# A change to a kernel

A Trainium2 kernel in raw Bass. Each change is traced through the code before it is run; then its result is given, and at the end why.

## The inputs

From the reference program:

~~~python
kernel_name = 'mk_decoder_preln_d2_seqx_r4_d0ef1d'
~~~

The reference program's inputs, by name, type and shape:

~~~text
x: float32 [16, 128, 256]
ctx_1024: float32 [16, 128, 256]
L0_attn_qkv_weight: float32 [768, 256]
L0_attn_proj_weight: float32 [256, 256]
L0_attn_proj_bias: float32 [256]
L0_xattn_Wq: float32 [256, 256]
L0_xattn_bq: float32 [256]
L0_xattn_Wk: float32 [256, 256]
L0_xattn_bk: float32 [256]
L0_xattn_Wv: float32 [256, 256]
L0_xattn_bv: float32 [256]
L0_xattn_Wo: float32 [256, 256]
L0_xattn_bo: float32 [256]
L0_ffn_router_w: float32 [8, 256]
L0_ffn_w1: float32 [8, 1024, 256]
L0_ffn_b1: float32 [8, 1024]
L0_ffn_w2: float32 [8, 256, 1024]
L0_ffn_b2: float32 [8, 256]
L1_attn_w_attn: float32 [256, 768]
L1_attn_b_attn: float32 [768]
L1_attn_w_proj: float32 [256, 256]
L1_attn_b_proj: float32 [256]
L1_xattn_Wq: float32 [256, 256]
L1_xattn_bq: float32 [256]
L1_xattn_Wk: float32 [256, 256]
L1_xattn_bk: float32 [256]
L1_xattn_Wv: float32 [256, 256]
L1_xattn_bv: float32 [256]
L1_xattn_Wo: float32 [256, 256]
L1_xattn_bo: float32 [256]
L1_ffn_classifier_weight: float32 [40, 256]
L1_ffn_e_score_correction_bias: float32 [40]
L1_ffn_gate_up_proj: float32 [40, 256, 256]
L1_ffn_down_proj: float32 [32, 256, 128]
~~~

## The kernel

This version passes the check below. Parts that the changes do not touch are left out, as marked.

~~~python
from contextlib import ExitStack
import concourse.bass as bass
from concourse import mybir
P = 128
NT = 16
TG = 4
NG = NT // TG
GT = TG * P
C = 256
KC = C // P
LN_EPS = 1e-5
LIN_EPS = 1e-15
# ... lines 13 to 17 left out
AX = mybir.AxisListType
def named_semaphores(ctx, nc, prefix, names):
    sems = {n: nc.alloc_semaphore(f"{prefix}_{n}") for n in names.split()}
    def give_back():
        nc.clear_and_free_semaphores(list(sems.values()))
        nc.all_engine_barrier()
    ctx.callback(give_back)
    return sems
# ... lines 26 to 29 left out
def tile_of(buf, i, t):
    return buf[:, bass.ds(i * TG + t, 1), :].rearrange("p a c -> p (a c)")
NORM_SEMS = "stats moments eps rstd normed biased"
# ... lines 33 to 44 left out
        dve.tensor_scalar(B["xn"][:, t, :], tile_of(xs, i, t), B["mv"][:, t, 0:1], B["rs"][:, t:t + 1],
                          ALU.subtract, ALU.mult).then_inc(S["normed"], 1)
def norm_pool(pool, S, B, K, i):
    pool.wait_ge(S["moments"], i * TG + TG)
    pool.tensor_tensor(B["ve"][:], B["mv"][:, :, 1], K["eps4"][:], ALU.add).then_inc(S["eps"], 1)
    pool.wait_ge(S["eps"], i + 1)
    pool.tensor_tensor(B["rs"][:], B["ve"][:], K["half4"][:], ALU.pow).then_inc(S["rstd"], 1)
def bias_pool(pool, S, xs, bias, i):
    for t in range(TG):
        pool.wait_ge(S["normed"], i * TG + t + 1)
        pool.tensor_tensor(tile_of(xs, i, t), tile_of(xs, i, t), bias[:], ALU.add).then_inc(S["biased"], 1)
def linear_attention(nc, K, xs, W, M, share):
    HD = 8
# ... lines 58 to 65 left out
        B = norm_buffers(sb, "n")
        xnT = sb("xnT", [P, KC, GT])
# ... lines 68 to 74 left out
        yT = sb("yT", [P, 2, KC, P])
        mx = [pb(f"mx{b}", [P, 512]) for b in range(2)]
        vk = [pb(f"vk{b}", [P, KC, 256]) for b in range(2)]
        pn = [pb(f"pn{b}", [P, KC, P + CH]) for b in range(2)]
        py = pb("py", [P, 512])
        po = pb("po", [P, 512])
        S = named_semaphores(ctx, nc, "la", NORM_SEMS + " ones full emptied vk masked nd den_eps den_inv y_ready turned yT out added")
        USES, PRE = 2 + 4 + 4, 4
        block = ctx.enter_context(nc.Block())
        head_of = K["heads8"][:].rearrange("p (b e) -> p b e", e=HD)[:, :, 0]
        def bodies(eng, body):
            with eng.Fori(0, NG - 1) as i:
                body(i, False)
            body(NG - 1, True)
        @block.sync
        def _(sp):
            split_load(sp, M)
            with sp.Fori(0, NG) as i:
                pieces_load(sp, M, i, *share)
            sp.wait_ge(M["s"]["cleared"], 16)
# ... lines 95 to 104 left out
            def body(i, last):
                pieces_split(pool, M, i, share, range(EARLY))
                if not last:
                    norm_pool(pool, S, B, K, i + 1)
                    bias_pool(pool, S, xs, W["bp"], i + 1)
                pieces_split(pool, M, i, share, range(EARLY, share[1]))
# ... lines 111 to 143 left out
                        dve.tensor_tensor(tile_of(xs, i, t), tile_of(xs, i, t), po[:, 0:C], ALU.add).then_inc(S["added"], 1)
# ... lines 145 to 150 left out
            def turned(i, n, t):
                act.wait_ge(S["full"], i * USES + n + 1)
                act.activation(xnT[:, :, t * P:(t + 1) * P], mx[t % 2][:, 0:C].rearrange("p (a b) -> p a b", a=KC),
                               ACT.Copy).then_inc(S["emptied"], 1)
# ... lines 155 to 180 left out
            def turn(i, n, t):
                pe.wait_ge(S["normed"], (i * TG + t + 1) if n < PRE else (i + 1) * TG + t + 1)
                if n >= 2:
                    pe.wait_ge(S["emptied"], i * USES + n - 1)
                for c in range(KC):
                    op = pe.transpose(mx[t % 2][:, c * P:(c + 1) * P], B["xn"][:, t, c * P:(c + 1) * P], K["ident"][:])
                op.then_inc(S["full"], 1)
# ... lines 188 to 242 left out
def softmax_attention(nc, K, xs, W, pre, ctx_dram=None, causal=False, M=None, share=None):
    NH, HD = 16, 16
# ... lines 245 to 247 left out
    with ExitStack() as ctx:
        def sb(n, s, d=F32):
            return ctx.enter_context(nc.sbuf_tensor(f"{pre}_{n}", s, d))
        def pb(n, s, d=F32):
            return ctx.enter_context(nc.psum_tensor(f"{pre}_{n}", s, d))
        B = norm_buffers(sb, "n")
        xnT = sb("xnT", [P, KC, GT])
        cT = sb("cT", [P, KC, GT]) if ctx_dram is not None else xnT
# ... lines 256 to 260 left out
        nm = sb("nm", [P, 2, 4])
        z = sb("z", [P, 2, 4])
        rz = sb("rz", [P, 2, 4])
        bq = sb("bq", [P, KC])
        yT = sb("yT", [P, KC, P])
        mx = [pb(f"mx{b}", [P, 512]) for b in range(2)]
        sc = [pb(f"sc{b}", [P, 4, P]) for b in range(2)]
        tp = [pb(f"tp{b}", [P, 4, P]) for b in range(2)]
        py = [pb(f"py{b}", [P, KC, P]) for b in range(2)]
        S = named_semaphores(ctx, nc, pre, NORM_SEMS + " zeros bq ctx_in full by_act by_dve scored maxed exped summed zinv scaled"
                  " pt_full pt pv yT")
# ... lines 272 to 276 left out
        block = ctx.enter_context(nc.Block())
# ... lines 278 to 296 left out
        def bodies(eng, body):
            with eng.Fori(0, NG - 1) as i:
                body(i, False)
            body(NG - 1, True)
# ... lines 301 to 315 left out
        def _(pool):
# ... lines 317 to 320 left out
            def body(i, last):
                if M is not None:
                    pieces_split(pool, M, i, share, range(share[1] // 4 * 2))
                if not last:
                    norm_pool(pool, S, B, K, i + 1)
                    bias_pool(pool, S, xs, W["bo"], i + 1)
                if M is not None:
                    pieces_split(pool, M, i, share, range(share[1] // 4 * 2, share[1]))
# ... lines 329 to 334 left out
        def _(dve):
# ... lines 336 to 339 left out
            def body(i, last):
# ... lines 341 to 358 left out
                        dve.tensor_reduce(nm[:, u % 2, :], sc[u % 2][:], AX.X, ALU.max, negate=True).then_inc(S["maxed"], 1)
# ... lines 360 to 362 left out
                        dve.tensor_reduce(z[:, u % 2, :], p[:, u % 2], AX.X, ALU.add).then_inc(S["summed"], 1)
# ... lines 364 to 374 left out
        def _(act):
# ... lines 376 to 378 left out
            def turned(t, mxb):
                act.activation(xnT[:, :, t * P:(t + 1) * P], mxb[:, 0:C].rearrange("p (a b) -> p a b", a=KC),
                               ACT.Copy).then_inc(S["by_act"], 1)
            for t in range(TG):
                act.wait_ge(S["full"], t + 1)
                turned(t, mx[t % 2])
            def body(i, last):
                for c in range(KC):
                    wait_full(act, i, f"q{c}", last)
                    act.activation(qT[:, c, :], bank(f"q{c}", last)[:], ACT.Identity, bias=bq[:, c:c + 1],
                                   scale=HD ** -0.5).then_inc(S["by_act"], 1)
                for s in range(UN + 4):
                    if s < UN:
                        u = s
                        act.wait_ge(S["maxed"], i * UN + u + 1)
# ... lines 394 to 398 left out
                    if 0 <= s - 2 < UN:
# ... lines 400 to 403 left out
                        act.activation(pT[:, u % 2], tp[u % 2][:], ACT.Copy).then_inc(S["pt"], 1)
                    if s >= 7 and (s - 7) % 4 == 0:
                        t = (s - 7) // 4
                        act.wait_ge(S["pv"], i * UN + 4 * t + 4)
                        act.activation(yT[:], py[t % 2][:], ACT.Copy).then_inc(S["yT"], 1)
# ... lines 409 to 414 left out
        def _(pe):
            pe.wait_ge(K["s"]["weights"], 16 * K["n_weights"])
            pe.wait_ge(K["s"]["consts"], K["n_consts"])
            pe.wait_ge(S["zeros"], 1)
            def turn(i, t, mxb):
                pe.wait_ge(S["normed"], i * TG + t + 1)
                for c in range(KC):
                    op = pe.transpose(mxb[:, c * P:(c + 1) * P], B["xn"][:, t, c * P:(c + 1) * P], K["ident"][:])
                op.then_inc(S["full"], 1)
# ... lines 424 to 427 left out
            def body(i, last):
                pe.wait_ge(S["by_act"], i * NA + TG)
                for what, src in (("wq", xnT), ("wk", cT)):
                    if what == "wk" and ctx_dram is not None:
                        pe.wait_ge(S["ctx_in"], i * 16 + 16)
                    for c in range(KC):
# ... lines 434 to 438 left out
                        op.then_inc(S["full"], 1)
                for t in range(TG):
# ... lines 441 to 444 left out
                    op.then_inc(S["full"], 1)
                def project(t):
                    pe.wait_ge(S["yT"], i * TG + t + 1)
                    wait_bank(pe, i, f"p{t}", last)
                    for kc in range(KC):
                        op = pe.matmul(bank(f"p{t}", last)[:, 0:C], yT[:, kc, :], W["wo"][:, kc, :],
                                       start=(kc == 0), stop=(kc == KC - 1))
                    op.then_inc(S["full"], 1)
                for s in range(UN + 6):
                    if s < UN:
# ... lines 455 to 467 left out
                        op.then_inc(S["scored"], 1)
                    if 0 <= s - 2 < UN:
# ... lines 470 to 473 left out
                        for j in range(4):
                            op = pe.transpose(tp[u % 2][:, j, :], p[:, u % 2, j, :], K["ident"][:])
                        op.then_inc(S["pt_full"], 1)
                    if 0 <= s - 3 < UN:
# ... lines 478 to 480 left out
                        if b == 0 and t >= 2:
                            pe.wait_ge(S["yT"], i * TG + t - 1)
                        for j, h in enumerate(heads(u)):
                            op = pe.matmul(py[t % 2][32 * b:32 * b + 32, j // 2, :], vp[:, t, h, :], pT[:, u % 2, j, :],
                                           start=(j % 2 == 0), stop=(j % 2 == 1), tile_position=(0, 32 * b))
                        op.then_inc(S["pv"], 1)
                    if s >= 8 and (s - 8) % 4 == 0 and (s - 8) // 4 < TG:
                        project((s - 8) // 4)
                    if s in TURN_AT and not last:
                        t = TURN_AT.index(s)
                        wait_bank(pe, i, f"T{t}", last)
                        turn(i + 1, t, bank(f"T{t}", last))
# ... lines 493 to 499 stand in the diff
        def pb(n, s, d=F32):
            return ctx.enter_context(nc.psum_tensor("ha_" + n, s, d))
        B = norm_buffers(sb, "n")
        xnT = sb("xnT", [P, KC, GT])
        cT = sb("cT", [P, KC, GT])
        q = sb("q", [P, 2, NH, HD])
        k = sb("k", [P, 2, NH, HD])
        vT = sb("vT", [P, 2, HD, NH])
        qk = sb("qk", [P, NH, NH, HD])
        wv = sb("wv", [P, NH, HD, NH])
        sc = sb("sc", [P, 2, NH, NH])
        sh = sb("sh", [P, 2, NH, NH])
        w = sb("w", [P, 2, NH, NH])
        nm = sb("nm", [P, 2, NH])
        z = sb("z", [P, 2, NH])
        rz = sb("rz", [P, 2, NH])
        o = sb("o", [P, 2, NH, HD])
        y = sb("y", [P, 2, C])
        yT = sb("yT", [P, 2, KC, P])
        mx = [pb(f"mx{b}", [P, 512]) for b in range(2)]
        pq = [pb(f"pq{b}", [P, 512]) for b in range(2)]
# ... lines 521 to 529 stand in the diff
                                     k[:, b].unsqueeze(1).to_broadcast([P, n, NH, HD]), ALU.mult)
        def wv_product(eng, b, lo, hi):
# ... lines 532 to 676 stand in the diff
                k2=sb("k2", [P, NT, NE]), key=sb("key", [P, NT, NE]), p8=sb("p8", [P, NT, 8]), eq=sb("eq", [P, NT, NE]),
                eq2=sb("eq2", [P, NT, NE]),
                past=sb("past", [1, 64, NE]), owner=sb("owner", [1, 64]),
                before=pb("before", [P, NT * NE]), per_tile=pb("per_tile", [P, NT * NE]))
def plan_vector(dve, S, L, K, M, NE):
    n = [0]
    def link(op):
        n[0] += 1
        op.then_inc(S["plan"], 1)
        dve.wait_ge(S["plan"], n[0])
    def over_tiles(ap):
        return ap.unsqueeze(1).to_broadcast([P, NT, NE])
# ... lines 689 to 691 left out
    for t in range(1, NT):
        link(dve.tensor_tensor(L["pre"][:, t, :], L["pre"][:, t - 1, :], per_tile[:, t - 1, :], ALU.add))
    link(dve.tensor_tensor(L["cnt"][:], L["pre"][:, NT - 1, :], per_tile[:, NT - 1, :], ALU.add))
    link(dve.tensor_tensor(L["more"][:], L["cnt"][:].unsqueeze(2).to_broadcast([P, NE, NT]),
                           K["steps"][:, 0:NT].unsqueeze(1).to_broadcast([P, NE, NT]), ALU.is_gt))
    link(dve.tensor_reduce(L["nb"][:], L["more"][:], AX.X, ALU.add))
    src, dst = L["nb"], L["e0"]
    d = 1
    while d < NE:
        dve.tensor_copy(dst[:, 0:d], src[:, 0:d])
        link(dve.tensor_tensor(dst[:, d:], src[:, d:], src[:, 0:NE - d], ALU.add))
        src, dst = dst, (L["e1"] if dst is L["e0"] else L["e0"])
# ... lines 704 to 725 left out
def split_load(sp, M):
    s = M["s"]
    sp.wait_ge(s["zeroed"], 1)
    sp.dma_start(M["sent"].rearrange("(b p) c -> p b c", p=P),
                 M["zero"][:].unsqueeze(1).to_broadcast([P, M["NB"], C])).then_inc(s["cleared"], 16)
    sp.dma_start(M["b1"][:], M["b1_dram"].rearrange("e p j -> p e j")).then_inc(s["b1"], 16)
def pieces_load(sp, M, i, first, n):
    for q in range(n):
        at = i * n + (first + q)
        sp.wait_ge(M["s"]["w_lo"], at + 1)
        sp.dma_start(M["stage"][:, q % 2, :], M["pieces"][bass.ds(at, 1)].rearrange("a p n -> p (a n)")).then_inc(M["w_in"][q % 2], 16)
# ... lines 737 to 740 left out
        pool.tensor_tensor(M["junk"][:, k:k + 1], M["zero"][:, 0:1], M["zero"][:, 1:2], ALU.add)
# ... lines 742 to 752 left out
def route(nc, K, xs, R, pre, NE, TOP, NR, M):
    NS = 8 - TOP
    l0 = NE == NR
    with ExitStack() as ctx:
        def sb(n, s, d=F32):
            return ctx.enter_context(nc.sbuf_tensor(f"{pre}_{n}", s, d))
        def pb(n, s, d=F32):
            return ctx.enter_context(nc.psum_tensor(f"{pre}_{n}", s, d))
        B = norm_buffers(sb, "n")
        xnT = sb("xnT", [P, KC, GT])
        nm = sb("nm", [P, TG])
        sh = sb("sh", [P, TG, NE])
        ex = sb("ex", [P, TG, NE])
        z = sb("z", [P, TG])
        rz = sb("rz", [P, TG])
# ... lines 768 to 777 left out
        mx = [pb(f"mx{b}", [P, 512]) for b in range(2)]
# ... lines 779 to 784 left out
        S = named_semaphores(ctx, nc, pre, NORM_SEMS + " consts full emptied logits shifted exped chain topped marked weighed cw_turned"
                  " cwT bias added counted plan placed scattered")
        block = ctx.enter_context(nc.Block())
# ... lines 788 to 825 left out
                dve.tensor_tensor(sh[:], lg[:], nm[:].unsqueeze(2).to_broadcast([P, TG, NE]), ALU.add).then_inc(S["shifted"], 1)
# ... lines 827 to 855 left out
                        dve.tensor_tensor(tile_of(xs, i, t), tile_of(xs, i, t), pbias[t % 2][:, 0:C], ALU.add).then_inc(S["added"], 1)
# ... lines 857 to 862 left out
                        dve.scalar_tensor_tensor(out=tile_of(xs, i, t), in0=B["xn"][:, t, :], scalar=zs[:, t:t + 1],
                                                 in1=tile_of(xs, i, t), op0=ALU.mult, op1=ALU.add).then_inc(S["added"], 1)
# ... lines 865 to 868 left out
        def _(act):
            with act.Fori(0, NG) as i:
                for t in range(TG):
                    act.wait_ge(S["full"], i * TG + t + 1)
                    src = mx[t % 2][:, 0:C].rearrange("p (a b) -> p a b", a=KC)
                    act.activation(xnT[:, :, t * P:(t + 1) * P], src, ACT.Copy)
                    if l0:
                        op = act.activation(tile_of(M["xn"], i, t), B["xn"][:, t, :], ACT.Copy)
# ... lines 877 to 917 left out
def gelu_blocks(nc, K, M, NE, H):
# ... lines 919 to 924 left out
    with ExitStack() as ctx:
        def sb(n, s, d=F32):
            return ctx.enter_context(nc.sbuf_tensor("gb_" + n, s, d))
# ... lines 928 to 937 left out
        W = {w: M[w][:].rearrange("p (h q) n -> p h (q n)", q=4) for w in ("wh", "wl")}
        px = [pb(f"px{b}", [P, 512]) for b in range(2)]
        ph = [pb(f"ph{b}", [P, UC, P]) for b in range(4)]
        py = [pb(f"py{b}", [P, 512]) for b in range(2)]
        S = named_semaphores(ctx, nc, "gb", "rows0 rows1 rows2 rows3 turned xhi xlo hid biased hi lo used y_out"
                             " stored0 stored1 stored2 stored3")
        rows = [S[f"rows{b}"] for b in range(BB)]
        stored = [S[f"stored{b}"] for b in range(BB)]
        block = ctx.enter_context(nc.Block())
        LAST = NB // BB - 1
        def bodies(eng, body):
            with eng.Fori(0, LAST) as i:
                body(i, False)
            body(LAST, True)
# ... lines 952 to 970 left out
        def _(pool):
            pool.sem_inc(S["biased"], 4)
            pool.sem_inc(S["lo"], 2)
            pool.sem_inc(S["used"], 4)
            pool.sem_inc(S["y_out"], 2)
            for m in range(BB):
                pool.sem_inc(stored[m], 16)
# ... lines 978 to 987 left out
                dve.tensor_tensor(hb[:, u % 2], ph[u % 4][:], b1, ALU.add).then_inc(S["biased"], 1)
# ... lines 989 to 1022 left out
            def body(i, last):
                for m in range(BB):
                    if m + 1 < BB or not last:
                        for k in range(UB):
                            gelu(i, (m + 1) * UB + k)
                            if k == 0 and (m + 3 < BB or not last):
                                high_x(i, m + 3)
                    out_rows(i, m)
# ... lines 1031 to 1039 left out
            def turn(i, m):
                pe.wait_ge(rows[m % BB], (i + m // BB) * 16 + 16)
                if m >= 2:
                    pe.wait_ge(S["xlo"], i * BB + m - 1)
                for c in range(KC):
                    op = pe.transpose(px[m % 2][:, c * P:(c + 1) * P], xr[:, m % BB, c * P:(c + 1) * P], K["ident"][:])
                op.then_inc(S["turned"], 1)
# ... lines 1047 to 1089 left out
def combine(nc, K, xs, M, loads, loaded):
# ... lines 1091 to 1093 left out
        S = named_semaphores(ctx, nc, "cb", "got0 got1 got2 got3 sum")
        arrived = [S[f"got{g}"] for g in range(NG)]
        block = ctx.enter_context(nc.Block())
        @block.sync
        def _(sp):
            for dst, src in loads:
                sp.dma_start(dst[:], src).then_inc(loaded, 16)
        @block.gpsimd
        def _(pool):
            for t in range(NT):
                for c in range(TOP):
                    pool.indirect_dma_start(out=got[:, t, c, :], out_offset=None, in_=M["back"],
                                            in_offset=bass.IndirectOffsetOnAxis(ap=M["place"][:, t, c:c + 1], axis=0),
                                            bounds_check=M["NB"] * P - 1, oob_is_err=False).then_inc(arrived[t // TG], 16)
        @block.vector
        def _(dve):
            for g in range(NG):
                dve.wait_ge(arrived[g], 16 * TG * TOP)
                for c in range(TOP):
                    if c:
                        dve.wait_ge(S["sum"], (g * TOP + c) * TG)
                    for t in range(g * TG, g * TG + TG):
                        dve.scalar_tensor_tensor(out=xs[:, t, :], in0=got[:, t, c, :], scalar=M["pw"][:, t, c:c + 1], in1=xs[:, t, :],
                                                 op0=ALU.mult, op1=ALU.add).then_inc(S["sum"], 1)
def silu_experts(nc, K, xs, M, w_dram, NR, I):
# ... lines 1119 to 1122 left out
    with ExitStack() as ctx:
        def sb(n, s, d=F32):
            return ctx.enter_context(nc.sbuf_tensor("se_" + n, s, d))
        def pb(n, s, d=F32):
            return ctx.enter_context(nc.psum_tensor("se_" + n, s, d))
# ... lines 1128 to 1137 left out
        py = [[pb(f"py{s}{b}", [P, 2, C]) for b in range(2)] for s in range(2)]
        S = named_semaphores(ctx, nc, "se", "w_in0 w_in1 w_in2 w_in3 w_hi w_lo picked gu silu prod hi lo used y_taken")
        w_in = [S["w_in0"], S["w_in1"], S["w_in2"], S["w_in3"]]
        SPLIT_AT = 0
        block = ctx.enter_context(nc.Block())
# ... lines 1143 to 1145 left out
        def _(sp):
            for p in range(EB):
                sp.dma_start(stage[:, p, :], w_dram[p]).then_inc(w_in[p], 16)
            with sp.Fori(1, NR // EB) as i:
                for p in range(EB):
                    sp.wait_ge(S["w_hi"], (i - 1) * EB + p + 1)
                    sp.wait_ge(S["w_lo"], (i - 1) * EB + p + 1)
                    sp.dma_start(stage[:, p, :], w_dram[bass.ds(i * EB + p, 1)].rearrange("a p n -> p (a n)")).then_inc(w_in[p], 16)
        NBODY = NR // EB
        def bodies(eng, body):
            with eng.Fori(0, NBODY - 1) as i:
                body(i, False)
            body(NBODY - 1, True)
        @block.scalar
        def _(act):
# ... lines 1161 to 1171 left out
            def body(i, last):
                for u in range(NU):
                    if u + 1 < NU or not last:
                        silu(i, u + 1)
                    high_h(i, u)
                    p = u // NG + 1
                    if u % NG == SPLIT_AT and (p < EB or not last):
                        split(i, p)
# ... lines 1180 to 1184 left out
        def _(dve):
            dve.sem_inc(S["y_taken"], 2)
            dve.sem_inc(S["prod"], 2)
            dve.sem_inc(S["used"], NHB)
# ... lines 1189 to 1207 left out
            def body(i, last):
# ... lines 1209 to 1222 left out
        def _(pe):
# ... lines 1224 to 1236 left out
            def second(i, u):
# ... lines 1238 to 1244 left out
                op.then_inc(S["used"], 1)
            def body(i, last):
                for u in range(NU):
                    if u + NL < NU or not last:
                        first(i, u + NL)
                    second(i, u)
# ... lines 1251 to 1253 left out
NE0, TOP0, H0 = 8, 2, 1024
NE1, NR1, TOP1, I1 = 40, 32, 6, 128
SCALE1 = 2.5
IN_LINEAR = 6
def sparse_buffers(ctx, nc, NE, H, TOP, pieces, b1_dram):
    NB = NT * TOP + NE
    ROWS = NB * P
    def sb(n, s, d=F32):
        return ctx.enter_context(nc.sbuf_tensor(f"sp_{n}", s, d))
    s = named_semaphores(ctx, nc, "sp", "zeroed cleared b1 w_in0 w_in1 w_hi w_lo")
# ... lines 1264 to 1269 left out
def mixture_buffers(ctx, nc, pre, NE):
    def sb(n, s, d=F32):
        return ctx.enter_context(nc.sbuf_tensor(f"{pre}_{n}", s, d))
    return dict(xh=sb("xh", [P, KC, NT * P], BF16), xl=sb("xl", [P, KC, NT * P], BF16), rw=sb("rw", [P, NT, NE]))
def decoder(nc, A, out):
    with ExitStack() as ctx:
        def sb(n, s, d=F32):
            return ctx.enter_context(nc.sbuf_tensor(n, s, d))
        xs = sb("xs", [P, NT, C])
        K = {"s": named_semaphores(ctx, nc, "g", "x weights consts zeroed stored")}
        K["ident"] = sb("ident", [P, P])
        K["identb"] = sb("identb", [P, P], BF16)
        K["causal"] = sb("causal", [P, 4, P], BF16)
# ... lines 1283 to 1290 left out
        M0 = dict(place=sb("place", [P, NT, 8], mybir.dt.int32), pw=sb("pw", [P, NT, TOP0]), rw=sb("rw0", [P, NT, NE0]),
                  sel=sb("sel", [P, NT, NE0], BF16))
        loads, later = [], []
# ... lines 1294 to 1302 left out
        WX = {k: square("L0_xattn_W" + k[1]) for k in ("wq", "wk", "wv", "wo")}
        WX.update(bq=column("L0_xattn_bq", KC), bk=column("L0_xattn_bk", KC), bv=spread("L0_xattn_bv"), bo=spread("L0_xattn_bo"))
        R0 = dict(w=square("L0_ffn_router_w", NE0), b2=sb("b2_0", [NE0, C]))
# ... lines 1306 to 1310 left out
        WA = dict(qkv=square("L0_attn_qkv_weight", 3 * C), wp=square("L0_attn_proj_weight"), bp=spread("L0_attn_proj_bias"))
        K["n_weights"] = len(loads)
        K["n_consts"] = 11
        with nc.sbuf_tensor("steps_i", [P, NT], mybir.dt.int32) as steps, \
                nc.sbuf_tensor("blocks_i", [1, NT * TOP0 + NE0], mybir.dt.int32) as blocks, nc.Block() as block:
            @block.sync
            def _(sp):
                for g in range(NG):
                    sp.dma_start(xs[:, g * TG:(g + 1) * TG, :],
                                 A["x"][g * TG:(g + 1) * TG].rearrange("b t c -> t b c")).then_inc(K["s"]["x"], 16)
                for dst, src in loads:
                    sp.dma_start(dst[:], src).then_inc(K["s"]["weights"], 16)
            @block.gpsimd
            def _(pool):
# ... lines 1325 to 1327 left out
                pool.memset(K["ident"][:], 0.0).then_inc(s["zeroed"], 1)
                pool.memset(K["identb"][:], 0.0).then_inc(s["zeroed"], 1)
                pool.memset(K["causal"][:], 0.0).then_inc(s["zeroed"], 1)
# ... lines 1331 to 1334 left out
                pool.iota(steps[:], pattern=[[P, NT]], base=0, channel_multiplier=0).then_inc(s["consts"], 1)
                pool.iota(blocks[:], pattern=[[1, NT * TOP0 + NE0]], base=0, channel_multiplier=0).then_inc(s["consts"], 1)
# ... lines 1337 to 1339 left out
                for name in ("ident", "identb"):
                    pool.affine_select(out=K[name][:], in_=K[name][:], compare_op=ALU.not_equal, fill=1.0, base=0,
                                       pattern=[[-1, P]], channel_multiplier=1).then_inc(s["consts"], 1)
                pool.affine_select(out=K["causal"][:], in_=K["causal"][:], compare_op=ALU.is_ge, fill=-1e30, base=0,
# ... lines 1344 to 1346 left out
                                   pattern=[[-8, 16], [0, 8]], channel_multiplier=1).then_inc(s["zeroed"], 1)
                pool.wait_ge(s["zeroed"], 9)
                pool.affine_select(out=h8, in_=h8, compare_op=ALU.is_ge, fill=0.0, base=7,
                                   pattern=[[8, 16], [0, 8]], channel_multiplier=-1).then_inc(s["consts"], 1)
            @block.vector
            def _(dve):
                s = K["s"]
                dve.wait_ge(s["consts"], 8)
                dve.tensor_copy(K["steps"][:], steps[:]).then_inc(s["consts"], 1)
                dve.tensor_copy(K["blocks"][:], blocks[:]).then_inc(s["consts"], 1)
                idr = K["ident"][:].rearrange("p (q r n) -> p r q n", q=4, r=2)
                dve.tensor_reduce(K["evenodd"][:], idr, AX.XY, ALU.add).then_inc(s["consts"], 1)
        with sparse:
            per_group = M0["PIECES"] // NG
            share = (0, IN_LINEAR), (NG * IN_LINEAR, per_group - IN_LINEAR)
            linear_attention(nc, K, xs, WA, M0, share[0])
            first.close()
            softmax_attention(nc, K, xs, WX, "xa", ctx_dram=A["ctx_T"], M=M0, share=share[1])
            with nc.sbuf_tensor("xn_rows", [P, NT, C], F32) as xn:
                M0["xn"] = xn
                route(nc, K, xs, R0, "r0", NE0, TOP0, NE0, M0)
            gelu_blocks(nc, K, M0, NE0, H0)
        square, column, spread = into(ctx, later)
        w_attn = square("L1_attn_w_attn", 3 * C)
        WS = dict(wq=w_attn[:, :, 0:C], wk=w_attn[:, :, C:2 * C], wv=w_attn[:, :, 2 * C:3 * C], wo=square("L1_attn_w_proj"))
        WS.update(bq=column("L1_attn_bq", KC), bk=column("L1_attn_bk", KC), bv=spread("L1_attn_bv"), bo=spread("L1_attn_b_proj"))
        WH = dict(wq=square("L1_xattn_Wq"), wkv=square("L1_xattn_Wkv", 2 * C), wo=square("L1_xattn_Wo"))
        WH.update({b: spread("L1_xattn_" + b) for b in ("bq", "bk", "bv", "bo")})
        R1 = dict(w=square("L1_ffn_classifier_weight", NE1), corr=spread("L1_ffn_corr", NE1), scale=SCALE1)
        K["n_weights"] += len(later)
        combine(nc, K, xs, M0, later, K["s"]["weights"])
        softmax_attention(nc, K, xs, WS, "sa", causal=True)
        head_attention(nc, K, xs, WH, A["ctx_T"])
        with ExitStack() as m:
            M = mixture_buffers(m, nc, "m1", NE1)
            route(nc, K, xs, R1, "r1", NE1, TOP1, NR1, M)
            silu_experts(nc, K, xs, M, A["L1_ffn_w"], NR1, I1)
        with nc.Block() as block:
            @block.sync
            def _(sp):
                s = K["s"]
                for g in range(NG):
                    sp.dma_start(out[g * TG:(g + 1) * TG].rearrange("b t c -> t b c"),
                                 xs[:, g * TG:(g + 1) * TG, :]).then_inc(s["stored"], 16)
                sp.wait_ge(s["stored"], 16 * NG)
def kernel(**inputs):
    import numpy as _np
    import concourse.bacc as _bacc
    from concourse import mybir as _mybir
    from concourse.bass_utils import run_bass_kernel_spmd as _run
    a = {k: _np.asarray(v) for k, v in inputs.items()}
    laid = {
        "x": a["x"],
        "ctx_T": a["ctx_1024"].reshape(NT * P, C).T.reshape(KC, P, NT * P),
        "L0_attn_qkv_weight": a["L0_attn_qkv_weight"].T,
        "L0_attn_proj_weight": a["L0_attn_proj_weight"].T,
        "L0_attn_proj_bias": a["L0_attn_proj_bias"],
# ... lines 1404 to 1433 left out
    arrays, A = {}, {}
    for name, v in laid.items():
        v = _np.ascontiguousarray(v)
        arrays[f"in_{name}"] = v
        A[name] = nc.dram_tensor(f"in_{name}", v.shape, _mybir.dt.from_np(v.dtype), kind="ExternalInput").ap()
# ... lines 1439 to 1442 left out
~~~

## The check

Each version is built for the chip and then run in the instruction-level simulator with its race detector on. The run must end, and the outputs must be finite and agree with the reference within bounds. A version can fail by a data race, a semaphore race, a deadlock, NaN or inf, wrong values, a read of memory that it has not written, or a refusal by the build. The simulator fills memory that was never written with NaN and refuses most reads of bytes that still belong to an earlier tile. The race detector takes semaphore waits and drains, with what follows from them, as order. Queue order serves between TensorE's matmuls and transposes, except in the row-tile case below; on another engine it does not order a compute instruction's write after an earlier compute instruction's read, whatever the distance. It also counts as data races, when nothing orders them, two engines on one PSUM bank and 32-partition quadrant, reads included; two matmuls from different row tiles of one tiling mode into one bank and quadrant; and two Pool instructions in which different Q7 cores both read or both write the same 16 partitions, the cores being counted from each operand's start partition. A wait on an engine's compute instruction covers its earlier compute instructions. Most reads of SBUF or PSUM bytes last written under another tensor's name are refused, padding included.

## Change 1, to the kernel above

~~~diff
--- before.py
+++ after.py
@@ -493,7 +493,7 @@
             bodies(pe, body)
 def head_attention(nc, K, xs, W, ctx_dram):
     NH, HD = 16, 16
-    NV = 9
+    NV = 7
     with ExitStack() as ctx:
         def sb(n, s, d=F32):
             return ctx.enter_context(nc.sbuf_tensor("ha_" + n, s, d))
@@ -521,9 +521,14 @@
         pk = [pb(f"pk{b}", [P, 512]) for b in range(2)]
         py = pb("py", [P, 512])
         po = pb("po", [P, 512])
-        S = named_semaphores(ctx, nc, "ha", NORM_SEMS + " ctx_in full emptied q_full k_full q_taken k_taken qk_dve qk_pool scored maxed"
+        S = named_semaphores(ctx, nc, "ha", NORM_SEMS + " ctx_in0 ctx_in1 ctx_in2 ctx_in3 full emptied q_full k_full q_taken k_taken qk_dve qk_pool scored maxed"
                   " shifted weighed wv_dve wv_pool summed zed zinv y_ready turned yT out added")
+        ctx_in = [S[f"ctx_in{t}"] for t in range(TG)]
         block = ctx.enter_context(nc.Block())
+        def bodies(eng, body):
+            with eng.Fori(0, NG - 1) as i:
+                body(i, False)
+            body(NG - 1, True)
         def qk_product(eng, b, lo, hi):
             n = hi - lo
             return eng.tensor_tensor(qk[:, lo:hi], q[:, b, lo:hi].unsqueeze(2).to_broadcast([P, n, NH, HD]),
@@ -532,145 +537,196 @@
             n = hi - lo
             return eng.tensor_tensor(wv[:, lo:hi], w[:, b, lo:hi].unsqueeze(2).to_broadcast([P, n, HD, NH]),
                                      vT[:, b].unsqueeze(1).to_broadcast([P, n, HD, NH]), ALU.mult)
+        def slot(buf, t):
+            return buf[:, :, t % TG * P:(t % TG + 1) * P]
         @block.sync
         def _(sp):
-            sp.dma_start(cT[:], ctx_dram[:, :, 0:GT].rearrange("k p t -> p k t")).then_inc(S["ctx_in"], 16)
+            for t in range(TG):
+                sp.dma_start(slot(cT, t), ctx_dram[:, :, t * P:(t + 1) * P].rearrange("k p t -> p k t")).then_inc(ctx_in[t], 16)
             with sp.Fori(1, NG) as i:
-                sp.wait_ge(S["k_full"], i * TG)
-                sp.dma_start(cT[:], ctx_dram[:, :, bass.ds(i * GT, GT)].rearrange("k p t -> p k t")).then_inc(S["ctx_in"], 16)
+                for t in range(TG):
+                    sp.wait_ge(S["k_full"], (i - 1) * TG + t + 1)
+                    sp.dma_start(slot(cT, t), ctx_dram[:, :, bass.ds(i * GT + t * P, P)].rearrange("k p t -> p k t")).then_inc(ctx_in[t], 16)
         @block.gpsimd
         def _(pool):
             pool.wait_ge(K["s"]["x"], 16 * NG)
             pool.wait_ge(K["s"]["weights"], 16 * K["n_weights"])
             pool.wait_ge(K["s"]["consts"], K["n_consts"])
-            with pool.Fori(0, NG) as i:
-                norm_pool(pool, S, B, K, i)
-                bias_pool(pool, S, xs, W["bo"], i)
-                for s in range(TG + 1):
-                    if s < TG:
-                        t = s
-                        pool.wait_ge(S["q_taken"], i * TG + t + 1)
-                        pool.wait_ge(S["k_taken"], i * TG + t + 1)
-                        if t >= 1:
-                            pool.wait_ge(S["scored"], i * TG + t)
-                        qk_product(pool, t % 2, NV, NH).then_inc(S["qk_pool"], 1)
-                    if s >= 1:
-                        t = s - 1
-                        pool.wait_ge(S["weighed"], i * TG + t + 1)
-                        if t >= 1:
-                            pool.wait_ge(S["summed"], i * TG + t)
-                        wv_product(pool, t % 2, NV, NH).then_inc(S["wv_pool"], 1)
-        def added(dve, i, t):
-            dve.wait_ge(S["out"], i * TG + t + 1)
-            dve.wait_ge(S["biased"], i * TG + t + 1)
-            dve.tensor_tensor(tile_of(xs, i, t), tile_of(xs, i, t), po[:, 0:C], ALU.add).then_inc(S["added"], 1)
+            def qk_pool(i, t):
+                pool.wait_ge(S["q_taken"], i * TG + t + 1)
+                pool.wait_ge(S["k_taken"], i * TG + t + 1)
+                if t >= 1:
+                    pool.wait_ge(S["scored"], i * TG + t)
+                qk_product(pool, t % 2, NV, NH).then_inc(S["qk_pool"], 1)
+            def wv_pool(i, t):
+                pool.wait_ge(S["weighed"], i * TG + t + 1)
+                if t >= 1:
+                    pool.wait_ge(S["summed"], i * TG + t)
+                wv_product(pool, t % 2, NV, NH).then_inc(S["wv_pool"], 1)
+            def body(i, last):
+                if not last:
+                    norm_pool(pool, S, B, K, i + 1)
+                    bias_pool(pool, S, xs, W["bo"], i + 1)
+                for s in range(TG):
+                    if s + 2 < TG or not last:
+                        qk_pool(i, s + 2)
+                    if s + 1 < TG or not last:
+                        wv_pool(i, s + 1)
+            norm_pool(pool, S, B, K, 0)
+            bias_pool(pool, S, xs, W["bo"], 0)
+            qk_pool(0, 0)
+            qk_pool(0, 1)
+            wv_pool(0, 0)
+            bodies(pool, body)
         @block.vector
         def _(dve):
             dve.wait_ge(K["s"]["x"], 16 * NG)
             dve.wait_ge(K["s"]["weights"], 16 * K["n_weights"])
             dve.wait_ge(K["s"]["consts"], K["n_consts"])
-            with dve.Fori(0, NG) as i:
-                norm_vector(dve, S, B, xs, i)
-                for s in range(TG + 2):
-                    if s < TG:
-                        t, b = s, s % 2
-                        dve.wait_ge(S["q_full"], i * TG + t + 1)
-                        dve.tensor_tensor(q[:, b].rearrange("p h d -> p (h d)"), pq[b][:, 0:C], W["bq"][:],
-                                          ALU.add).then_inc(S["q_taken"], 1)
-                        dve.wait_ge(S["k_full"], i * TG + t + 1)
-                        dve.tensor_tensor(k[:, b].rearrange("p h d -> p (h d)"), pk[b][:, 0:C], W["bk"][:], ALU.add)
-                        dve.tensor_tensor(vT[:, b], pk[b][:, C:2 * C].rearrange("p (h d) -> p d h", h=NH),
-                                          W["bv"][:].rearrange("p (h d) -> p d h", h=NH), ALU.add).then_inc(S["k_taken"], 1)
-                        dve.wait_ge(S["k_taken"], i * TG + t + 1)
-                        qk_product(dve, b, 0, NV).then_inc(S["qk_dve"], 1)
-                    if 0 <= s - 1 < TG:
-                        t, b = s - 1, (s - 1) % 2
-                        dve.wait_ge(S["weighed"], i * TG + t + 1)
-                        wv_product(dve, b, 0, NV).then_inc(S["wv_dve"], 1)
-                        dve.tensor_reduce(z[:, b, :], w[:, b], AX.X, ALU.add).then_inc(S["zed"], 1)
-                    if s < TG:
-                        t, b = s, s % 2
-                        dve.wait_ge(S["qk_dve"], i * TG + t + 1)
-                        dve.wait_ge(S["qk_pool"], i * TG + t + 1)
-                        dve.tensor_reduce(sc[:, b], qk[:], AX.X, ALU.add).then_inc(S["scored"], 1)
-                        dve.wait_ge(S["scored"], i * TG + t + 1)
-                        dve.tensor_reduce(nm[:, b, :], sc[:, b], AX.X, ALU.max, negate=True).then_inc(S["maxed"], 1)
-                        dve.wait_ge(S["maxed"], i * TG + t + 1)
-                        dve.tensor_tensor(sh[:, b], sc[:, b], nm[:, b, :].unsqueeze(2).to_broadcast([P, NH, NH]),
-                                          ALU.add).then_inc(S["shifted"], 1)
-                    if 0 <= s - 1 < TG:
-                        t, b = s - 1, (s - 1) % 2
-                        dve.wait_ge(S["zed"], i * TG + t + 1)
-                        dve.reciprocal(rz[:, b, :], z[:, b, :]).then_inc(S["zinv"], 1)
-                        dve.wait_ge(S["wv_dve"], i * TG + t + 1)
-                        dve.wait_ge(S["wv_pool"], i * TG + t + 1)
-                        dve.tensor_reduce(o[:, b], wv[:], AX.X, ALU.add).then_inc(S["summed"], 1)
-                        dve.wait_ge(S["zinv"], i * TG + t + 1)
-                        dve.wait_ge(S["summed"], i * TG + t + 1)
-                        dve.tensor_tensor(y[:, b, :].rearrange("p (h d) -> p h d", h=NH), o[:, b],
-                                          rz[:, b, :].unsqueeze(2).to_broadcast([P, NH, HD]), ALU.mult).then_inc(S["y_ready"], 1)
-                    if 0 <= s - 2 < TG:
-                        added(dve, i, s - 2)
+            def take(i, t):
+                b = t % 2
+                dve.wait_ge(S["q_full"], i * TG + t + 1)
+                dve.tensor_tensor(q[:, b].rearrange("p h d -> p (h d)"), pq[b][:, 0:C], W["bq"][:],
+                                  ALU.add).then_inc(S["q_taken"], 1)
+                dve.wait_ge(S["k_full"], i * TG + t + 1)
+                dve.tensor_tensor(k[:, b].rearrange("p h d -> p (h d)"), pk[b][:, 0:C], W["bk"][:], ALU.add)
+                dve.tensor_tensor(vT[:, b], pk[b][:, C:2 * C].rearrange("p (h d) -> p d h", h=NH),
+                                  W["bv"][:].rearrange("p (h d) -> p d h", h=NH), ALU.add).then_inc(S["k_taken"], 1)
+                dve.wait_ge(S["k_taken"], i * TG + t + 1)
+                qk_product(dve, b, 0, NV).then_inc(S["qk_dve"], 1)
+            def weigh(i, t):
+                b = t % 2
+                dve.wait_ge(S["weighed"], i * TG + t + 1)
+                wv_product(dve, b, 0, NV).then_inc(S["wv_dve"], 1)
+                dve.tensor_reduce(z[:, b, :], w[:, b], AX.X, ALU.add).then_inc(S["zed"], 1)
+            def score(i, t):
+                b = t % 2
+                dve.wait_ge(S["qk_dve"], i * TG + t + 1)
+                dve.tensor_reduce(sc[:, b, 0:NV], qk[:, 0:NV], AX.X, ALU.add)
+                dve.wait_ge(S["qk_pool"], i * TG + t + 1)
+                dve.tensor_reduce(sc[:, b, NV:], qk[:, NV:], AX.X, ALU.add).then_inc(S["scored"], 1)
+                dve.wait_ge(S["scored"], i * TG + t + 1)
+                dve.tensor_reduce(nm[:, b, :], sc[:, b], AX.X, ALU.max, negate=True).then_inc(S["maxed"], 1)
+                dve.wait_ge(S["maxed"], i * TG + t + 1)
+                dve.tensor_tensor(sh[:, b], sc[:, b], nm[:, b, :].unsqueeze(2).to_broadcast([P, NH, NH]),
+                                  ALU.add).then_inc(S["shifted"], 1)
+            def attend(i, t):
+                b = t % 2
+                dve.wait_ge(S["zed"], i * TG + t + 1)
+                dve.reciprocal(rz[:, b, :], z[:, b, :]).then_inc(S["zinv"], 1)
+                dve.wait_ge(S["wv_dve"], i * TG + t + 1)
+                dve.tensor_reduce(o[:, b, 0:NV], wv[:, 0:NV], AX.X, ALU.add)
+                dve.wait_ge(S["wv_pool"], i * TG + t + 1)
+                dve.tensor_reduce(o[:, b, NV:], wv[:, NV:], AX.X, ALU.add).then_inc(S["summed"], 1)
+                dve.wait_ge(S["zinv"], i * TG + t + 1)
+                dve.wait_ge(S["summed"], i * TG + t + 1)
+                dve.tensor_tensor(y[:, b, :].rearrange("p (h d) -> p h d", h=NH), o[:, b],
+                                  rz[:, b, :].unsqueeze(2).to_broadcast([P, NH, HD]), ALU.mult).then_inc(S["y_ready"], 1)
+            def added(i, t):
+                dve.wait_ge(S["out"], i * TG + t + 1)
+                dve.wait_ge(S["biased"], i * TG + t + 1)
+                dve.tensor_tensor(tile_of(xs, i, t), tile_of(xs, i, t), po[:, 0:C], ALU.add).then_inc(S["added"], 1)
+            def body(i, last):
+                if not last:
+                    dve.wait_ge(S["full"], (i + 1) * TG)
+                    dve.memset(B["junk"][:], 0.0)
+                    norm_vector(dve, S, B, xs, i + 1)
+                for s in range(TG):
+                    new, mid = s + 2 < TG or not last, s + 1 < TG or not last
+                    if new:
+                        take(i, s + 2)
+                    if mid:
+                        weigh(i, s + 1)
+                    if new:
+                        score(i, s + 2)
+                    added(i, s)
+                    if mid:
+                        attend(i, s + 1)
+            norm_vector(dve, S, B, xs, 0)
+            take(0, 0)
+            score(0, 0)
+            take(0, 1)
+            weigh(0, 0)
+            score(0, 1)
+            attend(0, 0)
+            bodies(dve, body)
         @block.scalar
         def _(act):
-            with act.Fori(0, NG) as i:
-                for t in range(TG):
-                    act.wait_ge(S["full"], i * TG + t + 1)
-                    act.activation(xnT[:, :, t * P:(t + 1) * P], mx[t % 2][:, 0:C].rearrange("p (a b) -> p a b", a=KC),
-                                   ACT.Copy).then_inc(S["emptied"], 1)
-                for s in range(TG + 1):
-                    if s < TG:
-                        t = s
-                        act.wait_ge(S["shifted"], i * TG + t + 1)
-                        act.activation(w[:, t % 2], sh[:, t % 2], ACT.Exp, scale=HD ** -0.5).then_inc(S["weighed"], 1)
-                    if s >= 1:
-                        t = s - 1
-                        act.wait_ge(S["turned"], i * TG + t + 1)
-                        act.activation(yT[:, t % 2], py[:, 0:C].rearrange("p (a b) -> p a b", a=KC),
-                                       ACT.Copy).then_inc(S["yT"], 1)
+            def turned(i, t):
+                act.wait_ge(S["full"], i * TG + t + 1)
+                act.activation(slot(xnT, t), mx[t % 2][:, 0:C].rearrange("p (a b) -> p a b", a=KC), ACT.Copy).then_inc(S["emptied"], 1)
+            def exponentials(i, t):
+                act.wait_ge(S["shifted"], i * TG + t + 1)
+                act.activation(w[:, t % 2], sh[:, t % 2], ACT.Exp, scale=HD ** -0.5).then_inc(S["weighed"], 1)
+            def y_turned(i, t):
+                act.wait_ge(S["turned"], i * TG + t + 1)
+                act.activation(yT[:, t % 2], py[:, 0:C].rearrange("p (a b) -> p a b", a=KC), ACT.Copy).then_inc(S["yT"], 1)
+            def body(i, last):
+                for s in range(TG):
+                    if not last:
+                        turned(i + 1, s)
+                    if s + 2 < TG or not last:
+                        exponentials(i, s + 2)
+                    if s + 1 < TG or not last:
+                        y_turned(i, s + 1)
+            for t in range(TG):
+                turned(0, t)
+            exponentials(0, 0)
+            exponentials(0, 1)
+            y_turned(0, 0)
+            bodies(act, body)
         @block.tensor
         def _(pe):
             pe.wait_ge(K["s"]["x"], 16 * NG)
             pe.wait_ge(K["s"]["weights"], 16 * K["n_weights"])
             pe.wait_ge(K["s"]["consts"], K["n_consts"])
-            with pe.Fori(0, NG) as i:
-                for t in range(TG):
-                    pe.wait_ge(S["normed"], i * TG + t + 1)
-                    if t >= 2:
-                        pe.wait_ge(S["emptied"], i * TG + t - 1)
-                    for c in range(KC):
-                        op = pe.transpose(mx[t % 2][:, c * P:(c + 1) * P], B["xn"][:, t, c * P:(c + 1) * P], K["ident"][:])
-                    op.then_inc(S["full"], 1)
-                pe.wait_ge(S["ctx_in"], i * 16 + 16)
-                for s in range(TG + 1):
-                    if s < TG:
-                        t, b = s, s % 2
-                        pe.wait_ge(S["emptied"], i * TG + t + 1)
-                        if t >= 2:
-                            pe.wait_ge(S["k_taken"], i * TG + t - 1)
-                        for kc in range(KC):
-                            op = pe.matmul(pq[b][:, 0:C], xnT[:, kc, t * P:(t + 1) * P], W["wq"][:, kc, :],
-                                           start=(kc == 0), stop=(kc == KC - 1))
-                        op.then_inc(S["q_full"], 1)
-                        for kc in range(KC):
-                            op = pe.matmul(pk[b][:], cT[:, kc, t * P:(t + 1) * P], W["wkv"][:, kc, :],
-                                           start=(kc == 0), stop=(kc == KC - 1))
-                        op.then_inc(S["k_full"], 1)
-                    if s >= 1:
-                        t, b = s - 1, (s - 1) % 2
-                        pe.wait_ge(S["y_ready"], i * TG + t + 1)
-                        if t >= 1:
-                            pe.wait_ge(S["yT"], i * TG + t)
-                        for c in range(KC):
-                            op = pe.transpose(py[:, c * P:(c + 1) * P], y[:, b, c * P:(c + 1) * P], K["ident"][:])
-                        op.then_inc(S["turned"], 1)
-                        pe.wait_ge(S["yT"], i * TG + t + 1)
-                        if t >= 1:
-                            pe.wait_ge(S["added"], i * TG + t)
-                        for kc in range(KC):
-                            op = pe.matmul(po[:, 0:C], yT[:, b, kc, :], W["wo"][:, kc, :],
-                                           start=(kc == 0), stop=(kc == KC - 1))
-                        op.then_inc(S["out"], 1)
+            def turn(i, t, used):
+                pe.wait_ge(S["normed"], i * TG + t + 1)
+                if used:
+                    pe.wait_ge(S["emptied"], i * TG + t - 1)
+                for c in range(KC):
+                    op = pe.transpose(mx[t % 2][:, c * P:(c + 1) * P], B["xn"][:, t, c * P:(c + 1) * P], K["ident"][:])
+                op.then_inc(S["full"], 1)
+            def project(i, t):
+                b = t % 2
+                pe.wait_ge(ctx_in[t % TG], (i + t // TG) * 16 + 16)
+                pe.wait_ge(S["emptied"], i * TG + t + 1)
+                if t >= 2:
+                    pe.wait_ge(S["k_taken"], i * TG + t - 1)
+                for kc in range(KC):
+                    op = pe.matmul(pq[b][:, 0:C], slot(xnT, t)[:, kc], W["wq"][:, kc, :], start=(kc == 0), stop=(kc == KC - 1))
+                op.then_inc(S["q_full"], 1)
+                for kc in range(KC):
+                    op = pe.matmul(pk[b][:], slot(cT, t)[:, kc], W["wkv"][:, kc, :], start=(kc == 0), stop=(kc == KC - 1))
+                op.then_inc(S["k_full"], 1)
+            def output(i, t):
+                b = t % 2
+                pe.wait_ge(S["y_ready"], i * TG + t + 1)
+                if t >= 1:
+                    pe.wait_ge(S["yT"], i * TG + t)
+                for c in range(KC):
+                    op = pe.transpose(py[:, c * P:(c + 1) * P], y[:, b, c * P:(c + 1) * P], K["ident"][:])
+                op.then_inc(S["turned"], 1)
+                pe.wait_ge(S["yT"], i * TG + t + 1)
+                if t >= 1:
+                    pe.wait_ge(S["added"], i * TG + t)
+                for kc in range(KC):
+                    op = pe.matmul(po[:, 0:C], yT[:, b, kc, :], W["wo"][:, kc, :], start=(kc == 0), stop=(kc == KC - 1))
+                op.then_inc(S["out"], 1)
+            def body(i, last):
+                for s in range(TG):
+                    if s + 3 < TG or not last:
+                        project(i, s + 3)
+                    if not last:
+                        turn(i + 1, s, True)
+                    if s + 1 < TG or not last:
+                        output(i, s + 1)
+            for t in range(TG):
+                turn(0, t, t >= 2)
+            for t in range(3):
+                project(0, t)
+            output(0, 0)
+            bodies(pe, body)
 def plan_buffers(sb, pb, NE):
     return dict(pre=sb("pre", [P, NT, NE]), cnt=sb("cnt", [P, NE]), more=sb("more", [P, NE, NT]), nb=sb("nb", [P, NE]),
                 e0=sb("e0", [P, NE]), e1=sb("e1", [P, NE]), base=sb("base", [P, NE]), k1=sb("k1", [P, NT, NE]),
~~~

### Trace

1. The hunks, in order.
   - `NV = 9` becomes 7. It splits the products into `qk` and `wv` on the head axis: DVE takes heads 0..6, Pool 7..15.
   - `ctx_in` becomes `ctx_in0..3`; `bodies` (three looped trips and a peeled last) and `slot` (128 columns of `xnT`/`cT`) are new.
   - SP: `cT` is loaded by slot, each reload gated by `k_full`.
   - Pool: `norm_pool`/`bias_pool` run one group ahead, `qk_pool` two tiles, `wv_pool` one.
   - DVE: `take`, `weigh`, `score`, `attend`, `added` are pipelined, with reduces split at `NV`, a wait on `full` and a memset of `B["junk"]`.
   - ACT and PE: `turned`, `exponentials`, `y_turned`, `project`, `turn`, `output` are reordered; banks `mx`, `pq`, `pk`, `py`, `po` are unchanged.

2. Coverage of tiles. Before the loop, `take`/`score` do tiles 0 and 1, `weigh`/`attend` tile 0, `project` 0..2, `output` 0. Body i does take 2..5, weigh 1..4, project 3..6, output 1..4, where an index of 4 or more is the next group. Trip 0 ends with take (1,1), project (1,2) and output (1,0); trip 1 starts with take (1,2), project (1,3) and output (1,1). The last body keeps take 2,3, weigh 1..3, project 3, output 1..3. The 16 tiles are each done once. All thresholds are linear in `i * TG + t`, and TG is even, so `t % 2` stays the right parity past t = 3.

3. The `cT` slots. Does a reload overwrite a slot still being read? SP waits `k_full >= (i - 1) * TG + t + 1`, reached when `project(i-1, t)` ends. The reader waits `ctx_in[t % TG] >= (i + t // TG) * 16 + 16`: (0,3) wants 16 on slot 3; (0,4) wants 32 on slot 0; (3,3) wants 64. The Trainium skill warns that two DMAs in flight on one semaphore can mix their counts. Here the next DMA on a slot is issued only after `k_full`, hence after PE passed the previous wait, so each semaphore has one DMA in flight.

4. `xnT` and `mx`. `turned(i+1, s)` overwrites slot s after waiting `full`. PE issues `turn(i+1, s)` after `project(i, s+3)`, and a wait on an engine's compute instruction covers its earlier compute instructions, so `project(i, s)` has finished reading. `project(0,4)` wants `emptied >= 5`, which is `turned(1,0)`, done in step 0. `turn(1,0,True)` wants `emptied >= 3`: tile 2, the previous user of `mx[0]`, is read. `turn(1,1)` wants 4, tile 3. Those banks have one owner at a time.

5. Norm buffers one group ahead. Could `norm_vector(i+1)` overwrite `xn`, `mv` or the statistics while group i uses them? `dve.wait_ge(S["full"], (i + 1) * TG)` needs all four transposes of group i, and each followed `normed`. So DVE's own reads and PE's reads of `xn` precede. `ve` and `rs` on Pool follow `moments` of the new group, which is behind that wait. The memset only writes `junk`. `norm_buffers` is among the lines left out, so the name and shape of `junk` are not shown; nothing printed contradicts it.

6. `xs`. Pool's `bias_pool(i+1)` writes group i+1 after `normed`; `added(i, s)` touches group i after `biased >= i*TG+s+1`. The tiles are distinct, and the same tile is ordered.

7. `q`, `k`, `vT`, two slots. `take(t)` overwrites slot t % 2, used by t-2. `score(t-2)` waited both `qk_dve` and `qk_pool`; it runs earlier on DVE. `vT` is read by both `wv` products; `attend(t-2)` waited `wv_dve` and `wv_pool`, and at s = t-2 it was the end of step s-1. For t = 2 it is the prologue's `attend(0, 0)`. Nothing is left open there.

8. `qk` and `wv`, one slot. Do the unsignalled first reduces, such as `sc[:, b, 0:NV]` from `qk[:, 0:NV]`, leave a read loose? The second reduce increments `scored` and DVE waits on it, which covers the first. The next DVE `qk_product` follows that wait; Pool waits `scored >= i*TG+t`, and t is 0 only in `qk_pool(0, 0)`. `wv` has the same shape with `summed`, and `weigh(t)` follows `attend(t-1)`. Shapes: [P,7,16,16] to [P,7,16], [P,9,16,16] to [P,9,16]. Pool's operands are SBUF, all from partition 0.

9. `sc`, `nm`, `sh`, `w`. `score(t)` rewrites slots of t-2. `weigh(t-1)` precedes it and waited `weighed` for t-1, so ACT had passed `shifted` for t-1, which covers the DVE reads of t-2 and the `exp` read of `sh`. ACT rewriting `w` waits `shifted` of t; DVE issued that after `weigh(t-2)` and after `attend(t-2)`, which waited `wv_pool`. In the prologue, `weigh(0,0)` sits before `score(0,1)`.

10. `z`, `rz`, `o`, `y`: is a DVE write after a DVE read left to queue order? `z` is closed by the `zinv` wait. `rz`, `o` are read by the multiply into `y`, with `y_ready`, which DVE never waits on directly. But `added(i, s)` precedes `attend(i, s+1)` and waits `out` of tile s, which PE issues after `y_ready` of tile s. That covers the multiply of tile s-1, the previous user of the slot, and PE's transpose reading that `y`. The order of these two calls is what closes it.

11. `py`, `po`, `yT`, `pq`, `pk`. `output(t)` waits `yT >= t` before `py` and `added >= t` before `po`. ACT rewrites `yT` slot after `turned` of t, behind the `po` matmuls of t-2. `project(0,2)` waits `k_taken >= 1`, (0,3) waits 2, (0,4) waits 3: `take(t-2)` has read both banks.

12. Deadlock, by hand. PE prologue: `output(0,0)` needs `attend(0,0)`, which needs `wv_pool(0,0)`, behind `qk_pool(0,1)`, behind `take(0,1)` and `scored >= 1`; all are in the DVE prologue before it. Body 0: DVE waits `full >= 4` (prologue), then norm with Pool's `norm_pool(1)`. PE step 0: `project(0,3)` needs `k_taken >= 2`; `turn(1,0)` needs `normed >= 5`; `output(0,1)` needs `attend(0,1)`. DVE step 0: `take(0,2)` (projected), `weigh(0,1)` (exp done in ACT's prologue), `score(0,2)` with `qk_pool(0,2)`, `added(0,0)` with `out >= 1`, then `attend`. ACT step 0: `turned(1,0)`, exp (0,2), then `y_turned(0,1)`, matching PE. Step 3 feeds trip 1: after `project(0,6)`, `turn(1,3)` gives `full >= 8`. The last trip only drops calls, consistently on all engines. No cycle appears.

13. Weighing. No printed access is unordered and no count falls short. The riskiest access is the reuse of `rz`/`o`/`y`, closed by `dve.wait_ge(S["out"], i * TG + t + 1)` in `added` ahead of `attend`. The remaining doubt is the unprinted definition of `junk`. The version is expected to pass.

Verdict before the run: it passes the check (chance of passing: 85 in 100).

### Result

The version passed the check.

## Why change 1 passed

A near version failed with a data race:

~~~text
RaceCondition: Single-core race (core 0)
WRITE(ha_n_xn) without proper synchronization with prior op READ(ha_n_xn) which is PE instruction #59, but this WRITE is only synchronized with PE instructions through #54.
Prior Instruction I-928 :  PE Matmult wait:S[ha_emptied]>=R[PE_tmp_878] out=[dt.float32@ha_mx1_set:[[512, 128], [1, 128]]] in=[dt.float32@ident_set:[[128, 128], [1, 128]], dt.float32@ha_n_xn_set+768:[[1024, 128], [1, 128]]] start_tensor_calc=True stop_tensor_calc=True is_transpose=True tile_size=(128, 128) tile_position=(0, 0) 
[cut]
~~~

From that version to this one (the hunks that bear on the fault; 6 others are left out):

~~~diff
--- before.py
+++ after.py
@@ -627,4 +629,6 @@
             def body(i, last):
                 if not last:
+                    dve.wait_ge(S["full"], (i + 1) * TG)
+                    dve.memset(B["junk"][:], 0.0)
                     norm_vector(dve, S, B, xs, i + 1)
                 for s in range(TG):
~~~

The easiest break is the one `xn` buffer. `norm_vector` for the next group now runs at the head of each DVE trip but the last, and `xn` is also read by PE's transposes. In the old loop `added` for tile 3 waited on `out`, issued after all four transposes of that group. Now `turn(i+1, 3)` is issued in PE step 3, after `output(i, 3)` in step 2, so the waits on `out` inside `added` no longer cover it. `dve.wait_ge(S["full"], (i + 1) * TG)` does: it needs all four transposes of group i before group i+1 is written.

The near version lacks that line and the memset of `B["junk"]` after it. Its message names an unordered write of `ha_n_xn` against PE instruction #59, synchronized only through #54. The read is at `ha_n_xn_set+768`, which is 3 × 256, so tile 3, into `ha_mx1`. Its wait value is a register, so likely it is the looped `turn(i + 1, 3, True)`. The writing instruction is cut; likely it is the `xn` write in the next trip's `norm_vector`.

The deciding rule is in the stated check: waits give order, and a wait on an engine's compute instruction covers its earlier compute instructions. The memset's purpose and the rest of `norm_vector` are not printed.

On a chip. No chip run of this version is shown, and a pass in the simulator leaves that open.

The trace in hindsight. Step 5 decided it: it closes the `xn` overwrite with the wait on `full`, the line the near version lacks. Step 10 is false in "The order of these two calls is what closes it". `attend(i, s+1)` reuses the slot of tile s-1, and `added(i, s-1)` in the step before had already waited `out` of that tile, which follows its `y_ready` and transpose; across trips `added(i-1, 3)` does the same for `attend(i, 1)`. Swapping the calls would leave that reuse ordered (not run). Step 13 therefore ranks as riskiest a place with order to spare, and passes over `xn`. Step 2 is too wide in "All thresholds are linear in `i * TG + t`": the `ctx_in` waits go by `(i + t // TG) * 16 + 16`, as step 3 has it. Step 5 left `junk` open because `norm_buffers` is left out; the pass shows that the memset builds and runs without a reported fault.

To carry over. When a producer is moved a group ahead over a single-copy buffer, check that each write comes after a wait on the previous group's last reader of the bytes it overwrites, since a later-stage wait that used to cover that reader may now be issued before it.
